# A change to a kernel

A Trainium2 kernel in raw Bass. Each change is traced through the code before it is run; then its result is given, and at the end why.

## The inputs

From the reference program:

~~~python
kernel_name = 'mk_xattn_ffn_d1_seqx_r4_10a197'
~~~

The reference program's inputs, by name, type and shape:

~~~text
x: float32 [16, 112, 256]
ctx_1024: float32 [16, 375, 256]
L0_xattn_w_sim: float32 [768]
L0_xattn_b_sim: float32 [1]
L0_xattn_W_qv: float32 [1024, 256]
L0_xattn_b_qv: float32 [256]
L0_ffn_ln1_w: float32 [4, 256]
L0_ffn_ln2_w: float32 [4, 256]
L0_ffn_wq: float32 [4, 256, 1024]
L0_ffn_wk: float32 [4, 256, 256]
L0_ffn_wv: float32 [4, 256, 256]
L0_ffn_wo: float32 [4, 1024, 256]
L0_ffn_wr: float32 [4, 256, 8]
L0_ffn_wg: float32 [4, 8, 256, 512]
L0_ffn_wu: float32 [4, 8, 256, 512]
L0_ffn_wd: float32 [4, 8, 512, 256]
~~~

## The kernel

This version passes the check below. Parts that the changes do not touch are left out, as marked.

~~~python
from contextlib import ExitStack
import concourse.bass as bass
from concourse import mybir
ALU = mybir.AluOpType
ACT = mybir.ActivationFunctionType
AX_X = mybir.AxisListType.X
F32 = mybir.dt.float32
BF16 = mybir.dt.bfloat16
U32 = mybir.dt.uint32
I32 = mybir.dt.int32
B, S, D = 16, 112, 256
CTX = 375
CR = 125
CB = CTX // CR
L, NH, NKV, HD = 4, 16, 4, 64
FF, E, TOPK = 512, 8, 2
# ... lines 17 to 20 left out
NP = B // PB
TN = PB * S
LEAD = 5
# ... lines 24 to 26 left out
PARTS = ((0, 9), (9, 12), (12, 16))
NPART = len(PARTS)
PN = max(z - a for a, z in PARTS)
WHOLE = -(-(PARTS[0][1] * S * TOPK - E * (SLOT - 1)) // SLOT)
NT = B * S * TOPK // SLOT + E - 1
TILES = ((NT + 1) // 2, NT // 2)
FIRST = PARTS[0][1] * S * TOPK // SLOT + E
FIRST2 = PARTS[1][1] * S * TOPK // SLOT + E
IN_TURN = 8
NK = NT - E
MA = PARTS[0][1] * S // SLOT
MORE = [-(-(z - PARTS[0][1]) * S // SLOT) for a, z in PARTS]
HROWS = NT * SLOT
assert NT % 2 == 1 and WHOLE % 2 == 0
DX = D + 4
EPS = 1e-05
# ... lines 43 to 48 stand in the diff
KP = KB * PAD
BLOCKS = [(i, j) for i in range(QB) for j in range(i + 1)]
C_ID, C_H = 0, 128
C_COS = C_H + PN
C_HEAD = C_COS
C_SIN = C_COS + S
C_LOW = C_SIN + S
C_ONE = C_LOW + S
C_E = C_ONE + 128
C_M = C_E + E
C_T = C_M + MA
C_ROWS = C_T + NK
C_CAUSAL = C_ROWS + 2 * S
C_G = C_CAUSAL + 2 * S
C_TRI = C_G + E
C_END = C_TRI + E * E
# ... lines 65 to 95 left out
        self.engine, self.sem, self.base, self.n = engine, sem, base, 0
# ... lines 97 to 100 left out
def xattn_ffn(nc, x, ctx_1024, w_sim, b_sim, W_qv, b_qv, ln1_w, ln2_w, wq, wk, wv, wo, wr, wg, wu, wd, const, out):
    with ExitStack() as stack:
# ... lines 103 to 157 left out
        prob = parena[:, :].rearrange("q (n k) -> q n k", n=NH)
# ... lines 159 to 213 left out
        rsum = sb("rsum", [S, 2, NH])
        rrec = sb("rrec", [S, NH])
# ... lines 216 to 221 left out
        ps = stack.enter_context(nc.psum_tensor("ps", [128, 8, 512], F32))
# ... lines 223 to 243 left out
        p_v, p_qk, p_sc, p_ot, p_wo, p_t2, p_lg, p_t1, p_rt = (sem(n) for n in (
            "p_v", "p_qk", "p_sc", "p_ot", "p_wo", "p_t2", "p_lg", "p_t1", "p_rt"))
        a_v, a_exp, a_ot, a_sq1, a_xn1, a_t1, a_sq2, a_t2, a_rt = (sem(n) for n in (
            "a_v", "a_exp", "a_ot", "a_sq1", "a_xn1", "a_t1", "a_sq2", "a_t2", "a_rt"))
        d_rope, d_max, d_sum, d_turn, d_wo, d_lg, d_x, d_yr, d_oh, d_rt, d_pos, d_te, d_out, d_gate = (sem(n) for n in (
            "d_rope", "d_max", "d_sum", "d_turn", "d_wo", "d_lg", "d_x", "d_yr", "d_oh", "d_rt", "d_pos", "d_te", "d_out", "d_gate"))
# ... lines 250 to 262 left out
        def bc(ap, axis, shape):
            return ap.unsqueeze(axis).to_broadcast(shape)
# ... lines 265 to 280 left out
        def _(sp):
# ... lines 282 to 326 left out
            def regroup(l, b):
                sp.wait_ge(d_turn, l * 32 + 2 * b + 2)
                sp.wait_ge(p_ot, l * 32 + 2 * b)
# ... lines 330 to 439 left out
        def _(pool):
# ... lines 441 to 455 left out
            def row_factors(b, out):
                pool.wait_ge(var_ready[out], b + 1)
                eps(norm_factors(rstd[out][:, b:b + 1], moments[out][:, b, 1:2], GB))
                pool.tensor_scalar(shift[out][:, b:b + 1], moments[out][:, b, 0:1], rstd[out][:, b:b + 1], -1.0,
                                   ALU.mult, ALU.mult).then_inc(factors_ready[out], 1)
            def product(b):
# ... lines 462 to 464 left out
                pool.tensor_tensor(ehT[:, b % 4, :, :], encT[:, b % 8, :, :], hqT[:, b % 4, :, :], ALU.mult).then_inc(eh_ready, 1)
# ... lines 466 to 469 left out
            def arrange_weights(n, a0=0, a1=4 * KD):
# ... lines 471 to 473 left out
                for piece in range(a0, a1):
# ... lines 475 to 481 left out
                    last = pool.tensor_scalar(dst, src, -SCALE, None, ALU.mult)
# ... lines 483 to 508 left out
            def rows_in(l, b):
                pool.wait_ge(gathered[b % 2], (l - 1) * (16 * TOPK * B // 2) + (b // 2 + 1) * 16 * TOPK)
                row = x_sb[:, b, 0:D]
                for k in range(TOPK):
                    y = y_in[:, b % 2, k, :]
                    eps(pool.tensor_scalar(y, y, wts[:, b, k:k + 1], None, ALU.mult))
                    ins = pool.tensor_tensor(row, row, y, ALU.add)
                    if k == 0:
                        eps(ins)
                ins.then_inc(d_yr, 1)
                pool.wait_ge(d_yr, l * B + b + 1)
                pool.tensor_scalar(row, row, CLIP, -CLIP, ALU.min, ALU.max).then_inc(d_x, 1)
            def attention(l):
                for b in range(B):
                    g, odd = b // 2, b % 2
                    more = g + 1 < NP
                    if l and b + LEAD + 1 < B:
                        if b + LEAD + 1 == PARTS[0][1]:
                            stored(l, NT)
                        gather(l, b + LEAD + 1)
                    if odd and g + 2 < NP:
                        in_factors(l, g + 2)
                    if odd and more:
# ... lines 532 to 541 stand in the diff
                        scatter_first(l, 0, PARTS[0][1])
            def scatter_row(h, b, k):
                pool.indirect_dma_start(
                    out=sorted_x if h == 0 else sorted_x[0:HROWS - WHOLE * SLOT, :],
                    out_offset=bass.IndirectOffsetOnAxis(ap=pos_x[:, b, k:k + 1], axis=0),
                    in_=x_sb[:, b, :], in_offset=None).then_inc(scattered[min(h, 1)], 16)
            def scatter(h, b):
                for k in range(TOPK):
                    scatter_row(h, b, k)
            def scatter_first(l, a, z):
                if a == 0:
                    pool.wait_ge(d_pos, l * NPART + 1)
                    alone(pool)
                for b in range(a, z):
                    scatter(0, b)
            def move_rows(l):
# ... lines 558 to 628 left out
        def _(pe):
# ... lines 630 to 717 left out
            def scores(l, b, p):
# ... lines 719 to 721 left out
                pe.wait_ge(g_rope, l * 32 + g * 4 + 2 * p + 2)
                def out(j):
                    return ps[0:S, score_bank(b, p) + j, 0:GN].rearrange("q (h k) -> q h k", h=4)
                for part, k0, k1 in ((0, 0, 64), (1, 64, S)):
                    for j in range(2):
                        js = slice(64 * j, 64 * j + 64)
                        pe.matmul(out(j)[:, :, k0:k1], causal_b[js, part, :], bc(rows_b[js, part, k0:k1], 1, [64, 4, k1 - k0]),
                                  start=(part == 0), stop=False)
                for i in range(4):
                    for j in range(2):
                        js = slice(64 * j, 64 * j + 64)
                        last = pe.matmul(out(j)[:, i, :], qT[g % 2][js, 4 * p + i, u * S:u * S + S],
                                         keys[g % 2][js, p, u * S:u * S + S], start=False, stop=(i == 3))
                last.then_inc(p_sc, 1)
            def layer(l, last_layer):
# ... lines 737 to 749 stand in the diff
                                out = ps[64 * j:64 * j + 64, weigh_bank(b, p), 0:GN].rearrange("d (h q) -> d h q", h=4)
                                if q0 == 0:
                                    out = out[:, :, 0:96].rearrange("d h (i q) -> d i h q", i=3)
                                    moved = probT[0:S, 0:3, 4 * unit:4 * unit + 4, :]
                                else:
                                    out, moved = out[:, :, 96:S], probT[0:S, 3, 4 * unit:4 * unit + 4, 0:S - 96]
                                last = pe.matmul(out, v_s[:, b % 4, unit * HD:unit * HD + HD], moved, start=True, stop=True)
                        last.then_inc(p_ot, 1)
                def turn_x(b):
                    bank, c = turned_at(b)
                    pe.wait_ge(d_wo, l * B + b + 1)
                    for k in range(KD):
                        last = pe.transpose(ps[:, bank, c + k * S:c + k * S + S],
                                            x_sb[:, b, 0:D].rearrange("p (m k) -> p k m", k=KD)[:, k], ident[0:S, 0:S])
                    last.then_inc(p_t2, 1)
                def route_logits(b):
                    bank, c = logits_at(b)
                    pe.wait_ge(a_t2, l * B + b + 1)
                    if b:
                        pe.wait_ge(d_lg, l * B + b)
                    for k in range(KD):
# ... lines 771 to 783 stand in the diff
                    N = (PARTS[h][1] - PARTS[h][0]) * TOPK
                    out_w = (N + 1) * E
                    hot = oh_b[h][:, :, :].rearrange("p a e -> p (a e)")
                    pe.matmul(ps[0:S, bank, RANKS:RANKS + out_w], ones_b[:, :], hot[:, 0:out_w], start=True, stop=False)
                    for n in range(2, N + 1):
                        pe.matmul(ps[0:S, bank, RANKS + n * E:RANKS + out_w], ones_b[:, :], hot[:, E:E + out_w - n * E],
                                  start=False, stop=False)
                    pe.matmul(ps[0:S, bank, RANKS:RANKS + out_w], low_b[:, :], hot[:, E:E + out_w], start=False, stop=True).then_inc(p_rt, 1)
                wr_l = wr_s[:, bass.ds(l, 1), :, :].rearrange("p a k e -> p (a k) e")
                def turn_tile(T, u, n, bank=5, at=0):
                    if isinstance(T, int) and WHOLE <= T < WHOLE + 2:
                        pe.wait_ge(ld_late[u], (l + 1) * 16)
                    else:
                        late_one = 0 if isinstance(T, int) and T < WHOLE else 1
                        pe.wait_ge(ld_xe[u], (l * (TILES[u] - 1) - late_one) * 16 + n * 16)
# ... lines 799 to 854 left out
                    if 0 <= m < LOADS:
                        heads_of(n, 0, m, 7)
                def iteration(b):
                    g, odd = b // 2, b % 2
                    more = g + 1 < NP
                    if b:
                        pe.wait_ge(a_exp, l * 32 + (2 if b == 1 else 2 * b - 1))
                        scores(l, b, 0)
                        if b > 1:
                            pe.wait_ge(a_exp, l * 32 + 2 * b)
                        if b == RANK_STEP + 1:
                            pe.wait_ge(d_rt, l * NPART + 1)
                        if b == MID_STEP + 1:
                            pe.wait_ge(d_rt, l * NPART + 2)
                        scores(l, b, 1)
# ... lines 870 to 875 stand in the diff
                        pe.wait_ge(a_v, l * NP + g + 1)
                        heads_of(l, g + 1, 1, 5)
                    if more and odd:
                        pe.wait_ge(d_rope, l * 40 + (g + 1) * LOADS + 2)
                        heads_of(l, g + 1, 3, 5)
                        pe.wait_ge(d_rope, l * 40 + (g + 1) * LOADS + 3)
                        heads_of(l, g + 1, 4, 4)
# ... lines 883 to 889 stand in the diff
                        out_project(b - 2, 1)
                    if more and not odd:
                        pe.wait_ge(d_rope, l * 40 + (g + 1) * LOADS + 1)
                        heads_of(l, g + 1, 2, 4)
                    if more and odd:
                        pe.wait_ge(d_rope, l * 40 + (g + 1) * LOADS + 4)
                        values(l, g + 1, 5)
# ... lines 897 to 904 stand in the diff
                            norm_turn(l, g + 2, k, 4, k * TN)
                    if b == 1:
                        pe.wait_ge(moe_done, l + 1)
                    if b:
                        weigh(b - 1)
                    if b == RANK_STEP or b == MID_STEP:
                        pe.wait_ge(a_exp, l * 32 + 2 * b + 2)
                        count_rows(0 if b == RANK_STEP else 1, 3)
                def tile(T, u, n, early=False, end=False, count=False, routed=False):
                    e = expert_of(T)
                    pe.wait_ge(m_xT, l * NT + T + 1)
                    pe.wait_ge(m_h, l * NT + T - 1)
                    up(T, u, e, wg_s, 2 * u, m_g)
                    if routed:
                        turn_x(B - 1)
# ... lines 920 to 935 left out
                    if early and end:
                        pe.wait_ge(m_h, l * NT + NT - 1)
                        scores(l + 1, 0, 0)
                    if isinstance(T, int) and T <= EARLY:
                        down(T - 1, 1 - u, None, expert_of(T - 1))
                    elif not (isinstance(T, int) and T == EARLY + 1):
                        down(T - 2, u, n - 1 - u - EARLY // 2, expert_of(T - 2))
                def pair(i):
                    tile(i * 2, 0, i + 1)
                    tile(i * 2 + 1, 1, i + 2)
                for b in range(B):
                    iteration(b)
                pe.wait_ge(ld_mw, (l + 1) * 16 * 3 * E)
                pe.wait_ge(d_te, l * 2 + 1)
                e0, e1 = expert_of(0), expert_of(1)
# ... lines 951 to 959 stand in the diff
                weigh(B - 1)
                turn_hidden(0)
                up(1, 1, e1, wu_s, 3, m_u)
                turn_x(B - 2)
                pe.wait_ge(a_ot, l * 32 + 2 * B - 1)
                turn_tile(2, 0, 2)
                route_logits(B - 2)
                for p in range(2):
                    out_project(B - 1, p)
                down(0, 0, None, e0)
                tile(2, 0, 2, routed=True)
                tile(3, 1, 3, count=True)
                for i in range(2, WHOLE // 2):
                    pair(i)
                pe.wait_ge(d_te, l * 2 + 2)
                alone(pe)
                pair(WHOLE // 2)
                with pe.Fori(WHOLE // 2 + 1, AHEAD // 2) as i:
                    pair(i)
                for T in range(AHEAD, NT):
                    tile(T, T % 2, (T + 1) // 2 + 1, early=not last_layer, end=(T == NT - 1))
                turn_hidden(NT - 1)
                down(NT - 2, 1, HID, expert_of(NT - 2))
# ... lines 983 to 1032 left out
        def _(act):
# ... lines 1034 to 1091 left out
                scale = ln1T[:, l, k:k + 1] if isinstance(l, int) else ln1T[:, bass.ds(l, 1), k]
                act.activation(xnT[:, g % 2, k, :], ps[:, bank, at:at + TN], ACT.Copy, scale=scale).then_inc(a_t1, 1)
            def copy_values(l, g, bank):
                act.wait_ge(p_v, l * NP + g + 1)
                c = g % 2 * 2
                act.activation(v_s[:, c:c + 2, :], ps[0:S, bank, :].rearrange("p (u n) -> p u n", u=2), ACT.Copy).then_inc(a_v, 1)
            def exponents(l, b, p, n0=0, n1=8):
                act.wait_ge(d_max, l * 32 + 2 * b + p + 1)
                for n in range(8 * p + n0, 8 * p + n1):
                    bank, h = n // 4 + score_bank(b, p) - 2 * p, n % 4
                    last = act.activation(prob[0:S, n, 0:S], ps[0:S, bank, h * S:h * S + S], ACT.Exp, bias=nmax[:, b % 2, n:n + 1], scale=-1.0, accum_out=rsum[:, b % 2, n:n + 1])
                if n1 == 8:
                    last.then_inc(a_exp, 1)
            def scale_probs(l, b):
                act.wait_ge(d_sum, l * B + b + 1)
                for n in range(8, NH):
# ... lines 1108 to 1115 stand in the diff
                    if b:
                        act.wait_ge(a_sq2, l * B + b)
                    act.activation(xsq[1], x_sb[:, b, 0:D], ACT.Square, scale=1.0 / 16,
                                   accum_out=ms2[:, b:b + 1]).then_inc(a_sq2, 1)
                def copy_out(b):
                    bank, c = turned_at(b)
                    act.wait_ge(p_t2, l * B + b + 1)
                    if b:
                        act.wait_ge(p_lg, l * B + b)
                    for k in range(KD):
                        last = act.activation(x2T[:, k, :], ps[:, bank, c + k * S:c + k * S + S], ACT.Copy,
                                              scale=ln2T[:, bass.ds(l, 1), k])
                    last.then_inc(a_t2, 1)
                def gate_exponents(h):
                    act.wait_ge(d_gate, l * NPART + h + 1)
                    n = PARTS[h][1] - PARTS[h][0]
# ... lines 1132 to 1142 left out
                    if not (isinstance(T, int) and T == 0):
                        act.wait_ge(m_h, l * NT + T)
                    act.activation(th, ps[:, 2 * u, :], ACT.Tanh, scale=er[:, u, 0:1]).then_inc(m_tanh, 1)
                def copy_hidden(T):
                    act.wait_ge(m_th, l * (EARLY + 1) + min(T, EARLY) + 1)
                    if T:
                        act.wait_ge(m_dn, l * NT + (T if T < EARLY else T - 1))
                    act.activation(hidT if T < EARLY else hidT_last, ps[:, 4, :].rearrange("p (c t) -> p c t", c=4),
                                   ACT.Copy).then_inc(m_hT, 1)
                def iteration(b):
                    g, odd = b // 2, b % 2
                    if b > 1:
                        copy_outputs(b - 2, 0)
                        copy_outputs(b - 2, 1)
                    if b + LEAD - 1 < B:
# ... lines 1158 to 1163 stand in the diff
                    if odd and g + 2 < NP:
                        norm_in(l, g + 2)
# ... lines 1166 to 1173 stand in the diff
                    if b == B - 1:
                        act.wait_ge(m_tx, l * NT + 2)
                        copy_tile(0, 0, 5)
                        copy_tile(1, 1, 5, KD * SLOT)
                    if b > 1:
                        square_out(b - 2)
                    if b == RANK_STEP + 1:
                        gate_exponents(0)
                    if b == MID_STEP + 1:
                        gate_exponents(1)
                def early(T, place):
                    n, at = l + 1, T - AHEAD
                    if place == 0:
                        if at == 2:
                            square_in(n, 1)
# ... lines 1189 to 1206 left out
                def tile(T, u, routed=False, ahead=False, end=False):
                    tanh(T, u)
                    if routed:
                        copy_out(B - 1)
                    if isinstance(T, int) and T <= EARLY:
                        copy_hidden(T - 1)
                    if routed:
                        square_out(B - 1)
                    if ahead:
                        early(T, 0)
                    if not end:
                        copy_tile(T + 1, 1 - u)
                    if ahead:
                        early(T, 1)
                for b in range(B):
                    iteration(b)
                copy_outputs(B - 2, 0)
# ... lines 1224 to 1229 stand in the diff
                copy_hidden(0)
                copy_out(B - 2)
                square_out(B - 2)
                copy_tile(2, 0)
                tile(2, 0, routed=True)
                tile(3, 1)
                gate_exponents(2)
                for T in range(4, EARLY + 2):
                    tile(T, T % 2)
                with act.Fori(EARLY // 2 + 1, AHEAD // 2) as i:
                    tile(i * 2, 0)
                    tile(i * 2 + 1, 1)
                for T in range(AHEAD, NT):
                    tile(T, T % 2, ahead=not last_layer, end=(T == NT - 1))
                copy_hidden(NT - 1)
# ... lines 1245 to 1304 left out
        def _(dve):
# ... lines 1306 to 1318 left out
            def row_max(b):
                dve.wait_ge(sim_done, b + 1)
                step(dve.tensor_reduce(row_top[:, b:b + 1], ps[0:S, 3, 0:CTX], AX_X, ALU.max))
                dve.tensor_scalar(row_neg[:, b:b + 1], row_top[:, b:b + 1], -1.0, None, ALU.mult).then_inc(max_ready, 1)
                dve.scalar_tensor_tensor(out=simmax[:, b:b + 1], in0=row_top[:, b:b + 1], scalar=bsim[:, :],
                                         in1=simrow[:, b:b + 1], op0=ALU.add, op1=ALU.add).then_inc(max_ready, 1)
            def scale_batt(m):
                dve.wait_ge(bt_exp, m + 1)
                step(dve.reciprocal(batt_rec[:, m:m + 1], batt_sum[:, m:m + 1]))
                dve.tensor_scalar(batt_row, batt_row, batt_rec[:, m:m + 1], None, ALU.mult).then_inc(bt_row, 1)
            def mix_weights(b):
# ... lines 1330 to 1335 left out
                for k in range(KD):
                    last = dve.scalar_tensor_tensor(out=wmix[:, b % 2, k, :], in0=wqv[:, 6 + k, :], scalar=hcT[:, b, k:k + 1],
                                                    in1=wqv[:, k, :], op0=ALU.mult, op1=ALU.add)
                last.then_inc(wm_ready, 1)
            def reciprocals(b):
                dve.wait_ge(exp_done, b + 1)
                dve.reciprocal(row_rec[:, b:b + 1], row_sum[:, b:b + 1]).then_inc(rec_ready, 1)
            def row_weights(b):
# ... lines 1344 to 1346 left out
                step(dve.scalar_tensor_tensor(out=scratch, in0=enc[:, b, :], scalar=1.0, in1=w1row, op0=ALU.mult, op1=ALU.mult,
                                              accum_out=simrow[:, b:b + 1]))
            def weigh_rows(b):
                dve.wait_ge(encT_ready, b + 1)
                for k in range(KD):
                    last = dve.tensor_scalar(e3T[:, k, :], encT[:, b % 8, k, :], wsT[:, 2, k:k + 1],
                                             wsT[:, 1, k:k + 1], ALU.mult, ALU.add)
                last.then_inc(e3_ready, 1)
            def batt_max(m):
# ... lines 1356 to 1359 left out
                dve.tensor_scalar(batt_neg[:, m:m + 1], batt_top[:, m:m + 1], -1.0, None, ALU.mult).then_inc(bt_top, 1)
# ... lines 1361 to 1366 left out
            def combine(step, l, b):
# ... lines 1368 to 1374 left out
                step(dve.scalar_tensor_tensor(out=row, in0=rows[0], scalar=wts[:, b, 0:1], in1=row, op0=ALU.mult, op1=ALU.add))
                dve.scalar_tensor_tensor(out=row, in0=rows[1], scalar=wts[:, b, 1:2], in1=row,
                                         op0=ALU.mult, op1=ALU.add).then_inc(d_yr, 1)
                dve.wait_ge(d_yr, l * B + b + 1)
            def rows_in(step, l, b):
                combine(step, l, b)
                dve.tensor_scalar(x_sb[:, b, 0:D], x_sb[:, b, 0:D], CLIP, -CLIP, ALU.min, ALU.max).then_inc(d_x, 1)
            def rotate(step, l, g, m, bank, between=None):
                dve.wait_ge(p_qk, l * 40 + g * LOADS + m + 1)
                out_c = k_flat[g % 2] if m == 0 else q_flat[g % 2][:, (m - 1) * GN:m * GN]
                def tokens(t):
                    return t.rearrange("p (b t) -> p b t", b=GB)
                if m == 0 and not (isinstance(l, int) and l == 0 and g == 0):
                    dve.wait_ge(g_rope, l * 32 + g * 4)
                if m == 2:
                    dve.wait_ge(d_rope, l * 40 + g * LOADS + 1)
                if m > 2:
                    dve.wait_ge(g_rope, l * 32 + g * 4 + m - 2)
                alone(dve)
                dve.stream_shuffle(rope[m % 2][:, :], ps[:, bank, 0:GN], [(i + 16) % 32 for i in range(32)]).then_inc(step.sem, 1)
                step.n += 1
                dve.tensor_tensor(tokens(out_c), tokens(ps[:, bank, 0:GN]), bc(cst[:, C_COS:C_COS + S], 1, [128, GB, S]), ALU.mult)
                dve.wait_ge(step.sem, step.base + step.n)
                ins = dve.tensor_tensor(tokens(rope[m % 2][:, :]), tokens(rope[m % 2][:, :]),
                                        bc(cst[:, C_SIN:C_SIN + S], 1, [128, GB, S]), ALU.mult)
                if m == 0:
                    if between and g > 1:
                        ins.then_inc(step.sem, 1)
                        step.n += 1
                        between(2 * g - 3)
                        dve.wait_ge(step.sem, step.base + step.n)
                    else:
                        step(ins)
                    ins = dve.tensor_tensor(out_c, out_c, rope[0][:, :], ALU.add)
                ins.then_inc(d_rope, 1)
            def maxima(step, l, b, p):
                dve.wait_ge(p_sc, l * 32 + 2 * b + p + 1)
                hs = slice(8 * p, 8 * p + 8)
                dve.tensor_reduce(nmax[:, b % 2, hs].rearrange("p (n h) -> p n h", n=2), heads(b, p), AX_X, ALU.min).then_inc(d_max, 1)
            def layer(l, last_layer):
                step = Steps(dve, dv, DVE_LEAD + (DVE_FIRST + (l - 1) * DVE_LAYER if l else 0))
# ... lines 1416 to 1426 stand in the diff
                    if b:
                        dve.wait_ge(ld_pt, (l * B + b - 1 + p) * 16 * len(BLOCKS))
                    elif l:
                        for u in range(2):
                            dve.wait_ge(st_ye[u], l * 16 * TILES[u] + 16)
                    else:
                        for u in range(2):
                            dve.wait_ge(st_ye[u], 16)
                    hs = slice(8 * p, 8 * p + 8)
                    dve.transpose(turned[:, 2 if p else b % 2, :, :, :],
                                  prob[:, hs, :].rearrange("q n (j k) -> q j n k", j=KB)).then_inc(d_turn, 1)
                def add_attention(b):
                    dve.wait_ge(p_wo, l * B + b + 1)
                    bank, c = out_at(b)
                    step(dve.tensor_tensor(x_sb[:, b, 0:D], ps[0:S, bank, c:c + D], x_sb[:, b, 0:D], ALU.add))
                    dve.tensor_scalar(x_sb[:, b, 0:D], x_sb[:, b, 0:D], CLIP, -CLIP, ALU.min, ALU.max).then_inc(d_wo, 1)
# ... lines 1443 to 1457 left out
                def choose(h):
                    b0, b1 = PARTS[h]
                    n, N, hs = b1 - b0, (b1 - b0) * TOPK, slice(b0, b1)
                    hot = hot_all[:, 0:N * E].rearrange("p (a e) -> p a e", e=E)
                    idxf = idxf_all[:, 0:N]
                    step(dve.tensor_copy(idxf.rearrange("p (b k) -> p b k", k=TOPK), idx[:, hs, 0:TOPK]))
                    step(dve.tensor_tensor(hot, bc(idxf, 2, [S, N, E]), bc(cst[0:S, C_E:C_E + E], 1, [S, N, E]), ALU.is_equal))
                    step(dve.tensor_copy(oh_b[h][:, 1:N + 1, :], hot))
                    dve.sem_inc(d_oh, 1)
                def factors(h):
                    b0, b1 = PARTS[h]
                    n, hs = b1 - b0, slice(b0, b1)
                    dve.wait_ge(g_r2, l * NPART + h + 1)
                    dve.tensor_tensor(gate[:, 0, 0:n], top[:, hs, 1], top[:, hs, 0], ALU.subtract)
                    dve.tensor_copy(x_sb[:, hs, D], r2[:, 0:n])
                    step(dve.tensor_scalar(x_sb[:, hs, D + 1], r2[:, 0:n], 0.5, None, ALU.mult))
                    step(dve.tensor_tensor(x_sb[:, hs, D + 2], r2[:, 0:n], x_sb[:, hs, D + 1], ALU.mult))
                    dve.tensor_tensor(gate[:, 0, 0:n], gate[:, 0, 0:n], r2[:, 0:n], ALU.mult).then_inc(d_gate, 1)
                def running(out, values):
                    step(dve.tensor_tensor(tri[:, :, :], bc(values, 1, [S, E, E]),
                                           cst[0:S, C_TRI:C_END].rearrange("p (a e) -> p a e", e=E), ALU.mult))
                    step(dve.tensor_reduce(out, tri[:, :, :], AX_X, ALU.add))
                def spread(row, N):
                    return bc(row, 1, [S, N, E])
                def copy_ranks(h, bank):
                    N = (PARTS[h][1] - PARTS[h][0]) * TOPK
# ... lines 1484 to 1486 left out
                def tiles_of_first():
                    N = PARTS[0][1] * TOPK
                    total = rank_all[:, N * E:(N + 1) * E]
                    step(dve.tensor_tensor(cnt[:, :, :], bc(total, 2, [S, E, MA]), bc(cst[0:S, C_M:C_M + MA], 1, [S, E, MA]), ALU.is_ge))
                    step(dve.tensor_reduce(whole[:, :], cnt[:, :, :], AX_X, ALU.add))
                def starts_of_first():
                    N = PARTS[0][1] * TOPK
                    total = rank_all[:, N * E:(N + 1) * E]
                    running(ends[:, 0, :], whole[:, :])
                    fit = tef[:, 0:WHOLE, 0:E]
                    step(dve.tensor_tensor(fit, bc(ends[0:1, 0, :], 1, [1, WHOLE, E]),
                                           bc(cst[0:1, C_T:C_T + WHOLE], 2, [1, WHOLE, E]), ALU.is_le))
                    step(dve.tensor_reduce(tes[:, 0:WHOLE], fit, AX_X, ALU.add))
                    dve.tensor_copy(tile_e[:, 0:WHOLE], tes[:, 0:WHOLE]).then_inc(d_te, 1)
                    step(dve.tensor_scalar(whole[:, :], whole[:, :], float(SLOT), None, ALU.mult))
                    step(dve.tensor_tensor(over[:, :], total, whole[:, :], ALU.subtract))
                    step(dve.scalar_tensor_tensor(out=first[:, :], in0=ends[:, 0, :], scalar=float(SLOT), in1=whole[:, :],
                                                  op0=ALU.mult, op1=ALU.subtract))
                    step(dve.tensor_tensor(jump[:, :], cst[0:S, C_G:C_G + E], whole[:, :], ALU.subtract))
                    step(dve.tensor_tensor(jump[:, :], jump[:, :], first[:, :], ALU.subtract))
                def place_first(part):
                    N = PARTS[0][1] * TOPK
                    rank = rank_all[:, 0:N * E].rearrange("p (a e) -> p a e", e=E)
                    mask = mask_all[:, 0:N * E].rearrange("p (a e) -> p a e", e=E)
                    far = jump_all[:, 0:N * E].rearrange("p (a e) -> p a e", e=E)
                    if part == 1:
                        step(dve.tensor_tensor(rank, rank, spread(jump[:, :], N), ALU.add))
                        step(dve.tensor_tensor(rank, rank, far, ALU.add))
                        places(0, rank)
                        return
                    step(dve.tensor_tensor(mask, rank, spread(whole[:, :], N), ALU.is_lt))
                    step(dve.tensor_tensor(rank, rank, spread(first[:, :], N), ALU.add))
                    step(dve.tensor_scalar(far, rank, float(WHOLE * SLOT), float(E * SLOT), ALU.is_ge, ALU.mult))
                    step(dve.tensor_tensor(far, far, spread(jump[:, :], N), ALU.subtract))
                    step(dve.tensor_tensor(far, far, mask, ALU.mult))
                def tiles_of_middle():
                    N = (PARTS[1][1] - PARTS[1][0]) * TOPK
# ... lines 1524 to 1526 left out
                    step(dve.tensor_tensor(count, bc(rank[:, N, :], 2, [S, E, MORE[1]]),
                                           bc(cst[0:S, C_M:C_M + MORE[1]], 1, [S, E, MORE[1]]), ALU.is_gt))
# ... lines 1529 to 1532 left out
                    step(dve.scalar_tensor_tensor(out=far_mid[:, :], in0=far_mid[:, :], scalar=float(SLOT), in1=cst[0:S, C_G:C_G + E],
                                                  op0=ALU.mult, op1=ALU.subtract))
                    step(dve.tensor_scalar(far_mid[:, :], far_mid[:, :], float((E - 1) * SLOT), None, ALU.add))
                def place_middle():
                    N = (PARTS[1][1] - PARTS[1][0]) * TOPK
# ... lines 1538 to 1541 left out
                    step(dve.tensor_tensor(far, far, spread(far_mid[:, :], N), ALU.mult))
# ... lines 1543 to 1545 left out
                def open_tiles():
                    step(dve.tensor_scalar(limit[:, :], extra[:, :], float(SLOT), float(SLOT), ALU.mult, ALU.add))
                    step(dve.scalar_tensor_tensor(out=near[:, :], in0=extra[:, :], scalar=0.0, in1=far_mid[:, :],
                                                  op0=ALU.is_gt, op1=ALU.mult))
                    step(dve.tensor_tensor(base[:, :], cst[0:S, C_G:C_G + E], near[:, :], ALU.add))
                def tiles_of_last():
                    N = (PARTS[2][1] - PARTS[2][0]) * TOPK
# ... lines 1553 to 1555 left out
                    step(dve.tensor_tensor(count, bc(rank[:, N, :], 2, [S, E, MORE[2]]),
                                           bc(cst[0:S, C_M:C_M + MORE[2]], 1, [S, E, MORE[2]]), ALU.is_gt))
# ... lines 1558 to 1562 left out
                    step(dve.scalar_tensor_tensor(out=jump[:, :], in0=jump[:, :], scalar=float(SLOT), in1=base[:, :],
                                                  op0=ALU.mult, op1=ALU.subtract))
                    step(dve.scalar_tensor_tensor(out=jump[:, :], in0=jump[:, :], scalar=float(E * SLOT), in1=limit[:, :],
                                                  op0=ALU.add, op1=ALU.subtract))
                def place_last():
                    N = (PARTS[2][1] - PARTS[2][0]) * TOPK
# ... lines 1569 to 1571 left out
                    step(dve.tensor_tensor(far, far, spread(jump[:, :], N), ALU.mult))
# ... lines 1573 to 1575 left out
                def experts_of_later():
                    T = NK - WHOLE
                    step(dve.tensor_tensor(tef[:, :, :], bc(ends[0:1, :, :].rearrange("p a e -> p (a e)"), 1, [1, T, NPART * E]),
                                           bc(cst[0:1, C_T + WHOLE:C_T + NK], 2, [1, T, NPART * E]), ALU.is_le))
                    step(dve.tensor_reduce(tes[:, :], tef[:, :, :], AX_X, ALU.add))
                    for h in range(1, NPART):
                        step(dve.tensor_scalar(tew[:, h - 1, :], tes[:, :], float(h * E), float(E), ALU.is_ge, ALU.mult))
# ... lines 1583 to 1585 left out
                def places(h, rank):
                    b0, b1 = PARTS[h]
                    N = (b1 - b0) * TOPK
                    hot = hot_all[:, 0:N * E].rearrange("p (a e) -> p a e", e=E)
                    y, x = (t[:, b0:b1, :].rearrange("p b k -> p (b k)") for t in (pos, pos_x))
                    step(dve.tensor_tensor(rank, rank, hot, ALU.mult))
                    step(dve.tensor_reduce(posf[:, 0:N], rank, AX_X, ALU.add))
                    step(dve.tensor_copy(y, posf[:, 0:N]))
                    step(dve.tensor_scalar(posn[:, 0:N], y, SLOT - 1, None, ALU.bitwise_and))
                    step(dve.tensor_scalar(posn[:, 0:N], posn[:, 0:N], 2.0, float((NT - 1) * SLOT), ALU.mult, ALU.add))
                    dve.tensor_tensor(x, posn[:, 0:N], y, ALU.subtract).then_inc(d_pos, 1)
                def gates(h):
                    b0, b1 = PARTS[h]
                    n, hs = b1 - b0, slice(b0, b1)
                    dve.wait_ge(a_rt, l * NPART + h + 1)
                    step(dve.tensor_scalar(gate[:, 0, 0:n], gate[:, 1, 0:n], 1.0, None, ALU.add))
                    step(dve.reciprocal(wts[:, hs, 0], gate[:, 0, 0:n]))
                    step(dve.tensor_tensor(wts[:, hs, 1], wts[:, hs, 0], gate[:, 1, 0:n], ALU.mult))
                for b in range(B):
                    g, odd = b // 2, b % 2
                    more = g + 1 < NP
                    if b:
                        maxima(step, l, b, 0)
# ... lines 1609 to 1630 stand in the diff
                        choose(1)
# ... lines 1632 to 1642 stand in the diff
                        place_middle()
                    if l == 0 and b == 0:
                        dve.wait_ge(x_ready, B)
                        dve.sem_inc(d_x, B - LEAD)
                        dve.sem_inc(d_yr, B - LEAD)
                    if b == RANK_STEP:
                        copy_ranks(0, 3)
                        tiles_of_first()
                    if b == RANK_STEP + 1:
                        place_first(0)
                    if b == MID_STEP:
                        copy_ranks(1, 3)
                def hidden(T, u):
                    inner = Steps(dve, dm, l * NT + T)
                    dve.wait_ge(m_tanh, l * NT + T + 1)
                    inner(dve.scalar_tensor_tensor(out=th, in0=th, scalar=1.0, in1=ps[:, 2 * u, :], op0=ALU.add, op1=ALU.mult))
                    dve.wait_ge(m_u, l * NT + T + 1)
                    dve.scalar_tensor_tensor(out=hid, in0=th, scalar=er[:, u, 1:2], in1=ps[:, 2 * u + 1, :],
                                             op0=ALU.mult, op1=ALU.mult).then_inc(m_h, 1)
# ... lines 1662 to 1679 left out
                def early(T):
                    n, at = l + 1, T - AHEAD
                    if 3 <= at < 3 + LOADS:
                        rotate(step, n, 0, at - 3, 7)
                    if at < LEAD:
                        rows_in(step, n, at)
# ... lines 1686 to 1760 left out
            for i in range(-4, B):
# ... lines 1762 to 1787 left out
                if i >= HEAD_STEP:
                    rotate(turns, 0, 0, i - HEAD_STEP, 7)
            mix_weights(B - 3)
            dve.wait_ge(x_ready, LEAD)
            dve.sem_inc(d_x, LEAD)
            dve.sem_inc(d_yr, LEAD)
# ... lines 1794 to 1809 left out
RANK_STEP = PARTS[0][1] + 2
# ... lines 1811 to 1835 left out
~~~

## The check

Each version is built for the chip and then run in the instruction-level simulator with its race detector on. The run must end, and the outputs must be finite and agree with the reference within bounds. A version can fail by a data race, a semaphore race, a deadlock, NaN or inf, wrong values, a read of memory that it has not written, or a refusal by the build. The simulator fills memory that was never written with NaN and refuses most reads of bytes that still belong to an earlier tile.

## Change 1, to the kernel above

~~~diff
--- before.py
+++ after.py
@@ -43,6 +43,7 @@
 CLIP = 100.0
 FAR = 1.0e9
 SCALE = float(HD) ** -0.5
+HALVES = (1, 0)
 KB = 4
 QB = 4
 PAD = 32
@@ -532,10 +533,11 @@
                         add_rotated(l, g + 1, 3)
                     if more:
                         add_rotated(l, g + 1, 4 if odd else 1)
-                    if l and b + LEAD < B:
-                        rows_in(l, b + LEAD)
                     if more and not odd:
                         add_rotated(l, g + 1, 2)
+                    if l and b + LEAD < B:
+                        pool.wait_ge(d_turn, l * 32 + 2 * b + 1)
+                        rows_in(l, b + LEAD)
                     if b == PARTS[0][1] + 1:
                         out_factors(l, 0)
                     if b == RANK_STEP + 2:
@@ -737,13 +739,13 @@
                 def weigh(b):
                     pe.wait_ge(ld_pt, (l * B + b + 1) * 16 * len(BLOCKS))
                     pe.wait_ge(a_v, l * NP + b // 2 + 1)
-                    if 0 < b < B - 1:
-                        pe.wait_ge(d_wo, l * B + b)
                     if b == B - 1:
                         pe.wait_ge(m_xT, l * NT + 2)
-                    for p in range(2):
-                        if p and b:
-                            pe.wait_ge(a_t2, l * B + min(b, B - 2))
+                    for p in HALVES:
+                        if p and b > 1:
+                            pe.wait_ge(a_t2, l * B + b - 1)
+                        if not p and 0 < b < B - 1:
+                            pe.wait_ge(d_wo, l * B + b)
                         for q0 in (0, 96):
                             for j in range(2):
                                 unit = 2 * p + j
@@ -771,13 +773,14 @@
                         last = pe.matmul(ps[0:S, bank, c:c + E], x2T[:, k, :], wr_l[:, k, :],
                                          start=(k == 0), stop=(k == KD - 1))
                     last.then_inc(p_lg, 1)
-                def out_project(b, p):
-                    pe.wait_ge(a_ot, l * 32 + 2 * b + p + 1)
+                def out_project(b, n):
+                    p = HALVES[n]
+                    pe.wait_ge(a_ot, l * 32 + 2 * b + n + 1)
                     bank, c = out_at(b)
                     for i in range(4):
                         last = pe.matmul(ps[0:S, bank, c:c + D], oT[:, p, i * S:i * S + S], wo_s[:, 4 * p + i, :],
-                                         start=(p == 0 and i == 0), stop=(p == 1 and i == 3))
-                    if p:
+                                         start=(n == 0 and i == 0), stop=(n == 1 and i == 3))
+                    if n:
                         last.then_inc(p_wo, 1)
                 def count_rows(h, bank):
                     pe.wait_ge(d_oh, l * NPART + h + 1)
@@ -870,6 +873,9 @@
                     else:
                         pe.wait_ge(ld_wv, (l + 1) * 16)
                         values(l, 0, 7)
+                    if b > 2:
+                        pe.wait_ge(a_ot, l * 32 + 2 * b - 2)
+                        turn_x(b - 3)
                     if more and not odd:
                         pe.wait_ge(a_t1, l * B + 2 * (g + 1) + 2)
                         heads_of(l, g + 1, 0, 4)
@@ -883,7 +889,6 @@
                     if b == 2:
                         pe.wait_ge(ld_wo, (l + 1) * 16 * 4)
                     if b > 2:
-                        pe.wait_ge(a_ot, l * 32 + 2 * b - 3)
                         route_logits(b - 3)
                     if b > 1:
                         out_project(b - 2, 0)
@@ -897,8 +902,6 @@
                     if b == B - 1:
                         for T in range(2):
                             turn_tile(T, T, 1, 5, T * KD * SLOT)
-                    if b > 1:
-                        turn_x(b - 2)
                     if odd and g + 2 < NP:
                         pe.wait_ge(d_rope, l * 40 + (g + 1) * LOADS + 5)
                         for k in range(KD):
@@ -951,9 +954,10 @@
                 pe.wait_ge(m_xT, l * NT + 2)
                 up(0, 0, e0, wg_s, 0, m_g)
                 up(0, 0, e0, wu_s, 1, m_u)
+                pe.wait_ge(a_ot, l * 32 + 2 * B - 2)
+                turn_x(B - 3)
                 pe.wait_ge(d_rt, l * NPART + 2)
                 up(1, 1, e1, wg_s, 2, m_g)
-                pe.wait_ge(a_ot, l * 32 + 2 * B - 3)
                 route_logits(B - 3)
                 for p in range(2):
                     out_project(B - 2, p)
@@ -1108,8 +1112,9 @@
                     last = act.activation(prob[0:S, n, 0:S], prob[0:S, n, 0:S], ACT.Copy, scale=rrec[:, n:n + 1])
                 last.then_inc(a_norm, 1)
             def layer(l, last_layer):
-                def copy_outputs(b, p):
-                    act.wait_ge(p_ot, l * 32 + 2 * b + p + 1)
+                def copy_outputs(b, n):
+                    p = HALVES[n]
+                    act.wait_ge(p_ot, l * 32 + 2 * b + n + 1)
                     act.activation(oT[:, p, :], ps[:, weigh_bank(b, p), 0:GN], ACT.Copy).then_inc(a_ot, 1)
                 def square_out(b):
                     act.wait_ge(d_wo, l * B + b + 1)
@@ -1158,6 +1163,8 @@
                         square_in(l, b + LEAD - 1)
                     if b:
                         exponents(l, b, 0)
+                        if b > 2:
+                            copy_out(b - 3)
                         exponents(l, b, 1)
                     else:
                         copy_values(l, 0, 7)
@@ -1166,8 +1173,6 @@
                     if odd and g + 1 < NP:
                         copy_values(l, g + 1, 5)
                     scale_probs(l, b)
-                    if b > 1:
-                        copy_out(b - 2)
                     if odd and g + 2 < NP:
                         for k in range(KD):
                             copy_in(l, g + 2, k, 4, k * TN)
@@ -1224,6 +1229,7 @@
                 copy_outputs(B - 2, 1)
                 act.wait_ge(d_turn, l * 32 + 32)
                 tanh(0, 0)
+                copy_out(B - 3)
                 tanh(1, 1)
                 copy_outputs(B - 1, 0)
                 copy_outputs(B - 1, 1)
@@ -1416,11 +1422,13 @@
                 def sums(b, p):
                     dve.wait_ge(a_exp, l * 32 + 2 * b + p + 1)
                     hs = slice(8 * p, 8 * p + 8)
+                    ins = dve.reciprocal(rrec[:, hs], rsum[:, b % 2, hs])
                     if p:
-                        dve.reciprocal(rrec[:, hs], rsum[:, b % 2, hs]).then_inc(d_sum, 1)
+                        ins.then_inc(d_sum, 1)
                     else:
-                        step(dve.reciprocal(rrec[:, hs], rsum[:, b % 2, hs]))
-                        step(dve.tensor_tensor(prob[0:S, hs, 0:S], prob[0:S, hs, 0:S], bc(rrec[:, hs], 2, [S, 8, S]), ALU.mult))
+                        step(ins)
+                def scale_first(b):
+                    step(dve.tensor_tensor(prob[0:S, 0:8, 0:S], prob[0:S, 0:8, 0:S], bc(rrec[:, 0:8], 2, [S, 8, S]), ALU.mult))
                 def turn_probs(b, p):
                     if p:
                         dve.wait_ge(a_norm, l * B + b + 1)
@@ -1609,22 +1617,22 @@
                         if b == MID_STEP:
                             gates(0)
                         maxima(step, l, b, 1)
-                    if b == RANK_STEP + 2:
-                        place_first(1)
                     if b == MID_STEP + 1:
                         tiles_of_middle()
                     if more:
                         rotate(step, l, g + 1, 3 if odd else 0, 5 if odd else 4)
+                        rotate(step, l, g + 1, 4 if odd else 1, 4 if odd else 5)
                     sums(b, 0)
-                    if more:
-                        rotate(step, l, g + 1, 4 if odd else 1, 4 if odd else 5)
                     sums(b, 1)
+                    scale_first(b)
                     if b > 2:
                         take_logits(b - 3)
                     if b > 1:
                         add_attention(b - 2)
                     if b > 2:
                         top_two(b - 3)
+                    if b == RANK_STEP + 2:
+                        place_first(1)
                     if b == RANK_STEP:
                         choose(0)
                     if b == MID_STEP:
@@ -1632,11 +1640,11 @@
                     turn_probs(b, 0)
                     if b == RANK_STEP:
                         factors(0)
-                    if b == RANK_STEP + 1:
-                        starts_of_first()
                     if more and not odd:
                         rotate(step, l, g + 1, 2, 4)
                     turn_probs(b, 1)
+                    if b == RANK_STEP + 1:
+                        starts_of_first()
                     if b == MID_STEP + 1:
                         factors(1)
                         copy_factors(0, 0)
~~~

### Trace

1. The diff, hunk by hunk:
 - A new constant `HALVES = (1, 0)`.
 - Pool: `rows_in` moves after `add_rotated(..., 2)`, behind `d_turn >= 32l+2b+1`.
 - PE `weigh`: half 1 first. `d_wo` guards only half 0, and `a_t2` drops from b to b-1 for half 1.
 - PE `out_project(b, n)`: half `HALVES[n]`, `a_ot >= 32l+2b+n+1`, with start/stop by n.
 - PE `iteration`: `turn_x(b-3)` moves before the heads, behind `a_ot >= 2b-2` under `b > 2`. The `a_ot >= 2b-3` wait before `route_logits` and the late `turn_x(b-2)` go.
 - PE tail: `turn_x(B-3)` is added.
 - ACT: `copy_outputs(b, n)` goes by HALVES. `copy_out(b-3)` sits between the exponent halves, plus one in the tail.
 - DVE: `sums` is split from `scale_first`; `rotate`, `place_first(1)` and `starts_of_first` move.

2. Pool. At b=0, l=1 the pool waits `d_turn >= 33`, given by `turn_probs(0, 0)`. Could the preceding `add_rotated(l, g+1, 2)` need a rotation behind that turn? It does on even b, and DVE issues `rotate(..., 2)` directly after `turn_probs(b, 0)`. That rotation waits only for `d_rope` of m=0, so no cycle forms. ACT's `square_in(l, b+LEAD-1)` needs row b+4, made in pool iteration b-1. At b=10, l=1 the last row, 15, waits for `d_turn >= 53`, from DVE iteration 10. This closes.

3. `weigh` and `p_ot`. Each half still increments once: b=0 gives 1 and 2. `copy_outputs(0, 0)` waits for 1 and takes half 1; `copy_outputs(0, 1)` waits for 2 and takes half 0. Indices match. In iteration 8 PE runs `weigh(7)`, where half 1 waits `a_t2 >= 6`, copies of rows 0 to 5. The newest transpose by then is `turn_x(5)`, so the turned bank is read out. For b=1 no transpose exists yet. For b=15 the count is 14 before and after the change.

4. `oT`. Could `copy_outputs(b)` overwrite what `out_project(b-1)` reads? `weigh(b)` follows `out_project(b-1)` on PE, and the Trainium skill's TensorE page says matmuls complete in program order. The `p_ot` wait covers it. Accumulation opens at n=0, i=0 and closes at n=1, i=3, so sums are complete.

5. Steady transposes. At b=7: `copy_outputs(5, 0..1)` raise `a_ot` to 12, PE waits for 12 = 2·7-2, then `turn_x(4)` waits `d_wo >= 5`, from DVE iteration 6. ACT `copy_out(4)` waits `p_t2 >= 5` and `p_lg >= 4`, the latter from `route_logits(3)` in iteration 6. `scores(7, 1)` precedes `turn_x(4)`, so the later exponents are not blocked. `route_logits(4)` waits `a_t2 >= 5`. No cycle.

6. Which bank holds `out_at`? Its definition is left out. The printed waits constrain it. In the old code `out_project(b, 0)` wrote the output bank after `a_ot >= 2b+1`, when only half 0's bank had been copied; had the output bank been half 1's, ACT's read of that bank would have been unordered. The `d_wo` wait stays in front of half 0 and applies already at b=1, before any logits exist, so what it protects is the projection result read by `add_attention(0)`. For rows below `B - 1` the output region thus shares half 0's weigh bank. A weigh result fills columns 0 to 447 and an output fills 256 of 512, so they must overlap in columns.

7. With half 0 now copied second, what orders `out_project(b-2, 0)` after that copy? For b > 2 the new `a_ot >= 2b-2` wait earlier in the iteration does. At b=2 that block is skipped. There `out_project(0, 0)` waits only `a_ot >= 32l + 1`, met by `copy_outputs(0, 0)`, the read of half 1's bank. ACT's `copy_outputs(0, 1)` then reads `ps[:, weigh_bank(0, 0), 0:GN]` while PE may already write `ps[0:S, bank, c:c + D]` with start=True.

8. Does another wait in PE iteration 2 close that? `a_exp >= 3` and `>= 4` are exponents of b=1, in ACT iteration 1. `g_rope` for g=1 comes from rotations issued by iteration 1. `a_t1 >= 6` is `copy_in(..., 2, ...)`, issued by ACT in iteration 1. `a_v >= 2` is `copy_values(1)`, also iteration 1. `ld_wo` is a load. None names ACT work after `copy_outputs(0, 1)`. The suspicion stands: PE's write and ACT's read of one bank are unordered, with shared bytes too. The skill's PSUM page calls for a semaphore guard by bank × quadrant between two engines.

9. Tail. PE waits `a_ot >= 2B-2 = 30` before `turn_x(13)`, covering `out_project(14, ...)`. `a_ot >= 31` before `route_logits(14)` now stands for half 1 of row 15 instead of half 0; its banks are in left-out lines, so it stays open.

10. DVE. `sums(b, 0)` ends in `step`, so `scale_first` sees `rrec[:, 0:8]`; half 1 goes to ACT through `d_sum`. `scale_first` touches prob heads 0 to 7 while `scale_probs` touches 8 to 15, disjoint. `rotate` for m=1 or 4 before `sums` needs heads PE issues without this iteration's sums. `place_first(1)` at b=13 still follows `starts_of_first` at b=12 and precedes the pool's wait on `d_pos`. These close.

11. Ranking. No count deadlocks and steady values are right. The gap at b=2 in every layer, `out_project(0, 0)` against `copy_outputs(0, 1)`, is missing on any schedule and would be met first by the race detector. The remaining doubt is the hidden bank map, which was inferred. The forecast is a data race.

Verdict before the run: it fails with a data race (chance of passing: 17 in 100).

### Result

The version failed with a data race.

~~~text
PsumBankConflict: PSUM bank conflict (core 0): PE WRITE(ps) and the earlier Activation READ(ps) both use PSUM bank 6, partitions 0-31, and nothing orders them: the earlier instruction is Activation instruction #243 and engine PE is only synchronized with Activation instructions through #242.
Prior Instruction I-17631 : ACT Activation wait:S[p_ot]>=2 out=[dt.float32@oT_set:[[896, 128], [1, 448]]] in=[dt.float32@ps_set+3072:[[4096, 128], [1, 448]], 0, 1, 0] func=ActivationFunctionType.Copy  update:S[a_ot]++1
Current Instruction I-4951 :  PE Matmult wait:S[a_ot]>=1 out=[dt.float32@ps_set+3072:[[4096, 112], [1, 256]]] in=[dt.float32@wo_s_set+1024:[[2048, 128], [1, 256]], dt.float32@oT_set+448:[[896, 128], [1, 112]]] start_tensor_calc=True stop_tensor_calc=False tile_size=(128, 128) tile_position=(0, 0) 
~~~

## Trying a fix

Step 7 found it. Bank 6 is `out_at(0)` and `weigh_bank(0, 0)`; Activation #243, waiting `p_ot>=2`, is `copy_outputs(0, 1)`, while the Matmult's `a_ot>=1` counts only #242. `out_project` needs both copies; the tail's `2 * B - 1` wait likely has the same slip.

~~~diff
--- before.py
+++ after.py
@@ -776,5 +776,5 @@
                 def out_project(b, n):
                     p = HALVES[n]
-                    pe.wait_ge(a_ot, l * 32 + 2 * b + n + 1)
+                    pe.wait_ge(a_ot, l * 32 + 2 * b + 2)
                     bank, c = out_at(b)
                     for i in range(4):
@@ -966,5 +966,5 @@
                 up(1, 1, e1, wu_s, 3, m_u)
                 turn_x(B - 2)
-                pe.wait_ge(a_ot, l * 32 + 2 * B - 1)
+                pe.wait_ge(a_ot, l * 32 + 2 * B)
                 turn_tile(2, 0, 2)
                 route_logits(B - 2)
~~~

Each projection now follows both copies of its row, so bank 6 is free at `b == 2`. In the tail, `turn_tile(2, 0, 2)` and `route_logits(B - 2)` again follow half 0's copy. Both copies stand together on ACT and need only the completed `weigh`, so no cycle arises. No count changes. The remaining risk is a conflict at a left-out bank position or in the moved DVE steps, which the first message may have hidden. Chance of passing: 82 in 100.

The patched version passed the check.

The run confirms the bank conflict at `b == 2` is gone; the patched version was not run on a chip. The `out_project` line cures it, giving up the overlap of half 1's projection with half 0's copy there. The tail wait is a guess at left-out banks, untested alone. In the forecast, "again follow" is false for `route_logits(B - 2)`: its `a_t2` wait already followed both copies, and row 15's projections came after it.

## Why change 1 failed

The rule is the race detector's: two engines' accesses to one PSUM bank in the same 32 partitions need an order. The Trainium skill's PSUM page says TensorE writing while ScalarE reads the same bank and quadrant raises `PSUM_COLLISION` and gives wrong reads. Before the change half 0 was copied first, so the first count freed its bank. A chip could be harmed whenever the two overlap, and an earlier write could destroy the half-0 result (not run).

The trace in hindsight. The forecast before the first run was right. Step 7 decided it, resting on step 6's inference about the left-out `out_at` and `weigh_bank`; the message confirms the shared bank 6 for row 0.

Step 2 is false in "That rotation waits only for `d_rope` of m=0": `rotate` first waits on `p_qk` as well. PE's matching `heads_of(l, g + 1, 2, 4)` waits on the same m=0 rotation, so no cycle arises from it.

Step 9 left the tail open. `route_logits(B - 2)` waits `a_t2 >= l * B + 15`, from a `copy_out` that ACT issues after both copies of row 15; of the work behind the `a_ot` wait, only `turn_tile(2, 0, 2)` comes before that `a_t2` wait. The patched version raises the `a_ot` wait to `l * 32 + 2 * B`, but the result does not show whether the old one was a fault.

To carry over. When two halves counted on one semaphore swap order, check for each threshold which half's PSUM read it now stands for, and test the first trips, where a stronger wait under an `if` is skipped.
